# A change to a kernel

A Trainium2 kernel in raw Bass. Each change is traced through the code before it is run; then its result is given, and at the end why.

## The inputs

From the reference program:

~~~python
kernel_name = 'mk_prb_d1_jaxref_r4_9d404d'
_drawn_inputs = setup_inputs
def setup_inputs(seed: int=0):
    np.random.seed(seed)
    _w = jnp.asarray
    def _L0_attn_setup():
        import jax, jax.numpy as jnp
        import numpy as np
        B, S, HID = (1, 512, 1024)
        NH, NKV = (32, 8)
        HD = HID // NH
        GROUPS = NH // NKV
        ROPE_THETA = 10000.0
        def _rope_cos_sin(seq_len, head_dim, dtype=jnp.float32):
            inv_freq = 1.0 / ROPE_THETA ** (jnp.arange(0, head_dim, 2, dtype=jnp.float32) / head_dim)
            t = jnp.arange(seq_len, dtype=jnp.float32)
            freqs = jnp.outer(t, inv_freq)
            emb = jnp.concatenate([freqs, freqs], axis=-1)
            return (jnp.cos(emb).astype(dtype), jnp.sin(emb).astype(dtype))
        def _rotate_half(x):
            x1, x2 = jnp.split(x, 2, axis=-1)
            return jnp.concatenate([-x2, x1], axis=-1)
        def _apply_rope(x, cos, sin):
            return x * cos[None, None] + _rotate_half(x) * sin[None, None]
        key = jax.random.key(seed)
        k1, k2, k3, k4, k5 = jax.random.split(key, 5)
        return {'hidden_states': jax.random.normal(k1, (B, S, HID), jnp.float32), 'Wq': jax.random.normal(k2, (NH * HD, HID), jnp.float32) * 0.02, 'Wk': jax.random.normal(k3, (NKV * HD, HID), jnp.float32) * 0.02, 'Wv': jax.random.normal(k4, (NKV * HD, HID), jnp.float32) * 0.02, 'Wo': jax.random.normal(k5, (HID, NH * HD), jnp.float32) * 0.02}
    _L0_attn_in = _L0_attn_setup()
    def _L0_ffn_setup():
        import jax, jax.numpy as jnp
        import numpy as np
        B, S, D, O, E, R = (2, 1024, 1024, 1024, 8, 16)
        TOP_K = 2
        SCALING = 32.0 / 16.0
        key = jax.random.key(seed)
        k = jax.random.split(key, 6)
        x = jax.random.normal(k[0], (B, S, D), dtype=jnp.float32)
        W_base = jax.random.normal(k[1], (O, D), dtype=jnp.float32) * 0.02
        b_base = jax.random.normal(k[2], (O,), dtype=jnp.float32) * 0.02
        W_router = jax.random.normal(k[3], (E, D), dtype=jnp.float32) * 0.01
        lora_A = jax.random.normal(k[4], (E, R, D), dtype=jnp.float32) * (1.0 / np.sqrt(D))
        lora_B = jax.random.normal(k[5], (E, O, R), dtype=jnp.float32) * 0.02
        return {'x': x, 'W_base': W_base, 'b_base': b_base, 'W_router': W_router, 'lora_A': lora_A, 'lora_B': lora_B}
    _L0_ffn_in = _L0_ffn_setup()
    _d = {'L0_attn_hidden_states': _L0_attn_in['hidden_states'], 'L0_attn_Wq': _L0_attn_in['Wq'], 'L0_attn_Wk': _L0_attn_in['Wk'], 'L0_attn_Wv': _L0_attn_in['Wv'], 'L0_attn_Wo': _L0_attn_in['Wo'], 'L0_ffn_W_base': _L0_ffn_in['W_base'], 'L0_ffn_b_base': _L0_ffn_in['b_base'], 'L0_ffn_W_router': _L0_ffn_in['W_router'], 'L0_ffn_lora_A': _L0_ffn_in['lora_A'], 'L0_ffn_lora_B': _L0_ffn_in['lora_B']}
    _x0 = _d['L0_attn_hidden_states']
    _d['L0_attn_hidden_states'] = jax.random.normal(jax.random.fold_in(jax.random.key(seed), 1), (2, 2048, 1024), dtype=_x0.dtype)
    del _x0
    return _d
def setup_inputs(seed=0):
    import zlib
    import numpy as np
    out = dict(_drawn_inputs(seed))
    spreads = {}
    factors = {'L0_attn_Wq': 5.396, 'L0_attn_Wk': 4.622, 'L0_ffn_b_base': 3.438}
    for name, (base, spread) in spreads.items():
        noise = np.random.default_rng([zlib.crc32(name.encode()), seed]).standard_normal(out[name].shape)
        drawn = base * np.exp(spread * noise) if base else spread * noise
        out[name] = jnp.asarray(drawn.astype(out[name].dtype))
    for name, factor in factors.items():
        out[name] = (out[name] * factor).astype(out[name].dtype)
    return out
~~~

## The kernel

This version passes the check below. Parts that the changes do not touch are left out, as marked.

~~~python
from contextlib import ExitStack
import concourse.bass as bass
from concourse import mybir
F32 = mybir.dt.float32
F32R = mybir.dt.float32r
BF16 = mybir.dt.bfloat16
U32 = mybir.dt.uint32
ALU = mybir.AluOpType
ACT = mybir.ActivationFunctionType
AX = mybir.AxisListType
P = 128
BATCH, SEQ, HID = 2, 2048, 1024
NH, NKV, HD = 32, 8, 32
GQ = NH // NKV
HALF = HD // 2
EXPERTS, RANK = 8, 16
TOKENS = BATCH * SEQ
TILES = TOKENS // P
KT = HID // P
KVW = NKV * HD
QKVW = HID + 2 * KVW
BANK = 512
QKH = NH + NKV
FT = QKH * HD // P
GROUPS = BATCH * NKV
CH = SEQ // BANK
KTILES = SEQ // P
PER = BANK // P
EPS = 1e-5
SM_SCALE = float(HD) ** -0.5
LORA_SCALE = 2.0
MROW = 3 * HD
KROWS = MROW + 2
ADW = EXPERTS * RANK
ARW = ADW + EXPERTS
REST = 3 * P
FIRST = HID - 2 * REST
class Scope:
    def __init__(self, nc, ctx, tag):
        self.nc, self.ctx, self.tag = nc, ctx, tag
    def sb(self, name, shape, dtype):
        return self.ctx.enter_context(self.nc.sbuf_tensor(f"{self.tag}_{name}", shape, dtype))
    def ps(self, name, shape, dtype=F32):
        return self.ctx.enter_context(self.nc.psum_tensor(f"{self.tag}_{name}", shape, dtype))
    def sem(self, name):
        return self.ctx.enter_context(self.nc.semaphore(f"{self.tag}_{name}"))
def by_pairs(eng, count, tile):
    tile(0, 0)
    tile(1, 1)
    with eng.Fori(1, count // 2 - 1) as i:
        tile(2 * i, 0)
        tile(2 * i + 1, 1)
    tile(count - 2, 0)
    tile(count - 1, 1)
def before(n, k):
    return isinstance(n, int) and n < k
def wait_alone(eng, sem, value, waited):
    eng.wait_ge(sem, value)
    eng.sem_inc(waited, 1)
def three_passes(pe, out, sta_hi, sta_lo, mov_hi, mov_lo, first, last):
    pe.matmul(out, sta_hi, mov_hi, start=first, stop=False)
    pe.matmul(out, sta_hi, mov_lo, start=False, stop=False)
    return pe.matmul(out, sta_lo, mov_hi, start=False, stop=last)
def project_qkv(nc, x, wq, wk, wv, rope, ident_d, q_s, k_s, v_s):
    with ExitStack() as ctx:
        s = Scope(nc, ctx, "p1")
        NAT = 4
# ... lines 68 to 118 left out
        NW = len(weights)
        BANKS = QKVW // BANK
        heads_in = [(c * BANK // HD, min((c + 1) * BANK // HD, QKH)) for c in range(BANKS)]
        w_ps = [tp[:], qkv[:, 0:KT * P], ft[:, 0:KT * P]]
        WPS = len(w_ps)
# ... lines 124 to 127 left out
            def load(n, u):
                if not before(n, 2):
                    wait_alone(sp, tp_ok, n - 1, waited)
                sp.dma_start(x_t[:, u, :], x[bass.ds(n * P, P), :]).then_inc(x_in[u], 16)
# ... lines 132 to 138 left out
            load(1, 1)
            def store(n, u):
                toks = bass.ds(n * P, P)
                wait_alone(sp, v_ok, n + 1, waited)
                sp.dma_start(v_s[toks, :], v_t[:, u, :]).then_inc(v_out[u], 16)
                for half, f, ready in ((0, f_hi, fh_ok), (1, f_lo, fl_ok)):
                    wait_alone(sp, ready, n + 1, waited)
                    sp.dma_start(q_s[half, :, toks].rearrange("(f p) t -> p f t", p=P),
                                 f[:, 0:HID // P, :].bitcast(F32)).then_inc(f_out, 16)
                    sp.dma_start(k_s[half, :, toks].rearrange("(f p) t -> p f t", p=P),
                                 f[:, HID // P:FT, :].bitcast(F32)).then_inc(f_out, 16)
            load(2, 0)
            by_pairs(sp, TILES - 4, lambda n, u: (load(n + 3, 1 - u), store(n, u)))
            load(TILES - 1, 1)
            for n in range(TILES - 4, TILES):
                store(n, n % 2)
            sp.wait_ge(f_out, 64 * TILES)
            for u in range(2):
                sp.wait_ge(v_out[u], 16 * TILES // 2)
        @block.gpsimd
        def _(pool):
            pool.memset(minus_half[:], -0.5).then_inc(mh_ok, 1)
            pool.wait_ge(mh_ok, 1)
            def rstd_of(n, u):
                wait_alone(pool, agg_ok, n + 1, waited)
                pool.tensor_scalar(var_eps[:, u:u + 1], mean_var[:, u, 1:2], EPS, None, ALU.add).then_inc(eps_ok, 1)
                pool.wait_ge(eps_ok, n + 1)
                pool.tensor_tensor(rstd[:, u:u + 1], var_eps[:, u:u + 1], minus_half[:], ALU.pow).then_inc(rstd_ok, 1)
            def rotate(n, u):
                pool.wait_ge(cs_ok, BANKS * (n + 1))
                if not before(n, 1):
                    pool.wait_ge(ft_ok, n)
                pool.tensor_tensor(rot[:], by_cos[:].rearrange("p h d -> p (h d)"),
                                   by_sin[:].rearrange("p h d -> p (h d)"), ALU.add).then_inc(rot_ok, 1)
            rstd_of(0, 0)
            def tile(n, u):
                if not (isinstance(n, int) and n == TILES - 1):
                    rstd_of(n + 1, 1 - u)
                rotate(n, u)
            by_pairs(pool, TILES, tile)
        @block.scalar
        def _(act):
            for n, (_, _, col) in enumerate(weights):
                act.wait_ge(w_tp, n + 1)
                act.activation(w_hi[:, :, col:col + P], w_ps[n % WPS].rearrange("p (k c) -> p k c", k=KT),
                               ACT.Copy).then_inc(w_hi_ok, 1)
            def x_hi(n, u):
                act.wait_ge(tp_ok, n + 1)
                if not before(n, 2):
                    act.wait_ge(mm_ok, BANKS * (n - 1))
                act.activation(xt_hi[:, u].rearrange("p k c -> p (k c)"), tp[:], ACT.Copy).then_inc(xh_ok, 1)
            def v_copy(n, u):
                act.wait_ge(cs_ok, BANKS * (n + 1))
                if not before(n, 2):
                    act.wait_ge(v_out[u], 8 * (n - u))
                act.activation(v_t[:, u, :], qkv[:, HID + KVW:QKVW], ACT.Copy).then_inc(v_ok, 1)
            def f_hi_copy(n):
                act.wait_ge(ft_ok, n + 1)
                if not before(n, 1):
                    act.wait_ge(f_out, 64 * n)
                act.activation(f_hi[:].rearrange("p f c -> p (f c)"), ft[:, 0:FT * P], ACT.Copy).then_inc(fh_ok, 1)
            x_hi(0, 0)
            def tile(n, u):
                if not before(n, 1):
                    f_hi_copy(n - 1)
                if not (isinstance(n, int) and n == TILES - 1):
                    x_hi(n + 1, 1 - u)
                v_copy(n, u)
            by_pairs(act, TILES, tile)
            f_hi_copy(TILES - 1)
        @block.tensor
        def _(pe):
            pe.wait_ge(consts_in, 16)
            for n in range(NW):
                pe.wait_ge(w_in[n % NAT], 16 * (n // NAT + 1))
                if n >= WPS:
                    pe.wait_ge(w_hi_ok, n - WPS + 1)
                    pe.wait_ge(w_lo_ok, n - WPS + 1)
                for k in range(KT):
                    mm = pe.transpose(w_ps[n % WPS][:, k * P:(k + 1) * P], w_nat[:, n % NAT, k * P:(k + 1) * P], ident[:])
                mm.then_inc(w_tp, 1)
            def turn_x(n, u):
                pe.wait_ge(xn_ok, n + 1)
                if before(n, 1):
                    pe.wait_ge(w_hi_ok, NW)
                    pe.wait_ge(w_lo_ok, NW)
                else:
                    pe.wait_ge(xh_ok, n)
                    pe.wait_ge(xl_ok, n)
                for k in range(KT):
                    mm = pe.transpose(tp[:, k * P:(k + 1) * P], x_t[:, u, k * P:(k + 1) * P], ident[:])
                mm.then_inc(tp_ok, 1)
            def products(n, u, c):
                if c == 0:
                    pe.wait_ge(xh_ok, n + 1)
                    pe.wait_ge(xl_ok, n + 1)
                if not before(n, 1):
                    pe.wait_ge(cs_ok, BANKS * (n - 1) + c + 1)
                    if c == BANKS - 1:
                        pe.wait_ge(v_ok, n)
                cols = slice(c * BANK, (c + 1) * BANK)
                for k in range(KT):
                    mm = three_passes(pe, qkv[:, cols], xt_hi[:, u, k, :], xt_lo[:, u, k, :],
                                      w_hi[:, k, cols], w_lo[:, k, cols], k == 0, k == KT - 1)
                mm.then_inc(mm_ok, 1)
            def turn_f(n):
                pe.wait_ge(rot_ok, n + 1)
                if not before(n, 1):
                    pe.wait_ge(fh_ok, n)
                    pe.wait_ge(fl_ok, n)
                for f in range(FT):
                    mm = pe.transpose(ft[:, f * P:(f + 1) * P], rot[:, f * P:(f + 1) * P], ident[:])
                mm.then_inc(ft_ok, 1)
            turn_x(0, 0)
            def tile(n, u):
                products(n, u, 0)
                if not before(n, 1):
                    turn_f(n - 1)
                products(n, u, 1)
                if not (isinstance(n, int) and n == TILES - 1):
                    turn_x(n + 1, 1 - u)
                products(n, u, 2)
            by_pairs(pe, TILES, tile)
            turn_f(TILES - 1)
        @block.vector
        def _(dve):
            def split_weights(n):
                col = weights[n][2]
                dve.wait_ge(w_hi_ok, n + 1)
                dve.tensor_tensor(w_lo[:, :, col:col + P], w_ps[n % WPS].rearrange("p (k c) -> p k c", k=KT),
                                  w_hi[:, :, col:col + P].bitcast(F32), ALU.subtract).then_inc(w_lo_ok, 1)
            def normalise(n, u):
                dve.wait_ge(x_in[u], 8 * (n - u) + 16)
                for c in range(HID // BANK):
                    dve.bn_stats(bn[:, u, c, :], x_t[:, u, c * BANK:(c + 1) * BANK]).then_inc(bn_ok, 1)
                wait_alone(dve, bn_ok, 2 * n + 2, waited)
                dve.bn_aggr(mean_var[:, u, :], bn[:, u].rearrange("p c s -> p (c s)")).then_inc(agg_ok, 1)
                dve.wait_ge(agg_ok, n + 1)
                dve.wait_ge(rstd_ok, n + 1)
                dve.tensor_scalar(x_t[:, u, :], x_t[:, u, :], mean_var[:, u, 0:1], rstd[:, u:u + 1],
                                  ALU.subtract, ALU.mult).then_inc(xn_ok, 1)
            def x_lo(n, u):
                dve.wait_ge(xh_ok, n + 1)
                dve.tensor_tensor(xt_lo[:, u].rearrange("p k c -> p (k c)"), tp[:],
                                  xt_hi[:, u].rearrange("p k c -> p (k c)").bitcast(F32),
                                  ALU.subtract).then_inc(xl_ok, 1)
            def rotary(n, u, c):
                h0, h1 = heads_in[c]
                dve.wait_ge(mm_ok, BANKS * n + c + 1)
                if c == 0 and not before(n, 1):
                    dve.wait_ge(rot_ok, n)
                q = qkv[:, h0 * HD:h1 * HD].rearrange("p (h d) -> p h d", d=HD)
                table = rope_t[:, bass.ds(n, 1), :]
                wide = lambda a, b: table[:, :, a:b].broadcast_to([P, h1 - h0, b - a])
                dve.tensor_tensor(by_cos[:, h0:h1, :], q, wide(0, HD), ALU.mult)
                dve.tensor_tensor(by_sin[:, h0:h1, 0:HALF], q[:, :, HALF:HD], wide(HD, HD + HALF), ALU.mult)
                dve.tensor_tensor(by_sin[:, h0:h1, HALF:HD], q[:, :, 0:HALF], wide(HD + HALF, 2 * HD),
                                  ALU.mult).then_inc(cs_ok, 1)
            def f_lo_sub(n):
                dve.wait_ge(fh_ok, n + 1)
                dve.tensor_tensor(f_lo[:].rearrange("p f c -> p (f c)"), ft[:, 0:FT * P],
                                  f_hi[:].rearrange("p f c -> p (f c)").bitcast(F32), ALU.subtract).then_inc(fl_ok, 1)
            for n in range(NW):
                if n == NW - 2:
                    normalise(0, 0)
                split_weights(n)
            x_lo(0, 0)
            dve.wait_ge(rope_in, 16)
            def tile(n, u):
                if not (isinstance(n, int) and n == TILES - 1):
                    normalise(n + 1, 1 - u)
                rotary(n, u, 0)
                if not before(n, 1):
                    f_lo_sub(n - 1)
                rotary(n, u, 1)
                if not (isinstance(n, int) and n == TILES - 1):
                    x_lo(n + 1, 1 - u)
                rotary(n, u, 2)
            by_pairs(dve, TILES, tile)
            f_lo_sub(TILES - 1)
def max_banks(i):
    banks = [("whole", i, h, c) for c in range(i // PER) for h in range(GQ)]
    per = PER // (i % PER + 1)
    return banks + [("part", i, h, per) for h in range(0, GQ, per)]
def step_banks(c, j):
    a = j - PER * c
    if a < 0:
        return [("whole", c, j, h, 1) for h in range(GQ)]
    per = {0: 1, 1: 2, 2: GQ}.get(a)
    banks = [("rest", c, j, h, per) for h in range(0, GQ, per)] if per else []
    return banks + [("diagonal", c, j, 0, GQ)]
STEPS = [(c, j) for c in range(CH) for j in range(PER * (c + 1))]
NS = len(STEPS)
FIRST_STEP = [STEPS.index((c, 0)) for c in range(CH)]
LAST = [STEPS.index((c, PER * (c + 1) - 1)) for c in range(CH)]
BANKS = [(t, bank) for t, (c, j) in enumerate(STEPS) for bank in step_banks(c, j)]
NB = len(BANKS)
ENDS = [max(b for b in range(NB) if BANKS[b][0] == t) for t in range(NS)]
STARTS = [min(b for b in range(NB) if BANKS[b][0] == t) for t in range(NS)]
RING = 3
NP = 8
CHAIN = 6
def max_order():
    uses, due = [], []
    for i in range(KTILES):
        for bank in max_banks(i):
            uses.append(bank)
            if due and due[0][0] == len(uses):
                uses.append(("turn", due.pop(0)[1]))
        if i % PER == PER - 1:
            due.append((len(uses) + CHAIN, i // PER))
    return uses + [("turn", c) for _, c in due]
ORDER = max_order()
N_USES = len(ORDER)
N_PIECES = sum(use[0] != "turn" for use in ORDER)
assert N_USES % RING == 0
def count(kind, n):
    return sum((use[0] == "turn") == (kind == "turn") for use in ORDER[:n])
def piece_done(i):
    return 1 + max(count("piece", n) for n, use in enumerate(ORDER) if use[0] != "turn" and use[1] == i)
def take_after(i):
    end = 1 + max(n for n, use in enumerate(ORDER) if use[0] != "turn" and use[1] == i)
    return min(n for n in range(end, N_USES) if ORDER[n][0] != "turn") if i < KTILES - 1 else end - 1
LARGEST_AFTER = {take_after(i): i for i in range(KTILES)}
def q_from(t):
    c, j = STEPS[t]
    return max(0, j - PER * c) * P
def sum_schedule():
    added, summed = {}, {}
    for c in range(CH):
        for j in range(0, PER * (c + 1), PER):
            t = STEPS.index((c, j))
            for k in range(1, PER):
                added[t + k] = t
            summed.setdefault(min(NS - 1, t + PER + 2 + (c == CH - 1)), []).append(t)
    return added, summed
ADDED, SUMMED = sum_schedule()
ADDS = sorted(ADDED)
SUMS = [x for t in sorted(SUMMED) for x in SUMMED[t]]
EVENTS = [e for t in range(NS) for e in [("weigh", t)] + [("sum", x) for x in SUMMED.get(t, [])]]
NE = len(EVENTS)
CHUNK_SUMS = [[x for x in SUMS if STEPS[x][0] == c] for c in range(CH)]
LOADS = 7
def weighed(t):
    return EVENTS.index(("weigh", t)) + 1
def summed(t):
    return EVENTS.index(("sum", t)) + 1
def left(t):
    taken = [weighed(t)]
    if t in SUMS:
        taken.append(summed(t))
    if t in ADDED:
        taken.append(summed(ADDED[t]))
    return max(taken)
def wait_after_start(eng, sem, value):
    if not (isinstance(value, int) and value <= 0):
        eng.wait_ge(sem, value)
class Plan:
    LOAD, SWITCH, DRAIN, WAKE, LEAD = 105, 88, 190, 50, 0.62
    LATENCY = {"sp": {"maxima": 2000, "load": 5000}}
    def __init__(self):
        self.orders = {"pe": [], "act": [], "dve": [], "pool": [], "sp": []}
        self.free = dict.fromkeys(("act", "dve", "pool", "sp"), 0.0)
        self.queue = {e: [] for e in self.free}
        self.blocked, self.done = [], {}
        self.now = self.last_start = 0.0
        self.mode = "full"
        self.at = {"max": 0, "logits": 0, "value": 0}
        self.ends = {"max": GROUPS * N_USES, "logits": GROUPS * NB, "value": GROUPS * NE}
        for c in range(CH):
            self.post("sp", ("load", 0, c), 4060, [("load", 0, c - 1)] if c else [])
            self.post("sp", ("load", 1, c), 4060, [("maxima", 0, c)])
        while any(self.at[k] < self.ends[k] for k in self.at):
            self.serve(self.now)
            kind = self.choose()
            if kind:
                self.issue(kind)
            else:
                starts = [max(q[0][0] + self.WAKE, self.free[e]) for e, q in self.queue.items() if q]
                self.now = max(self.now + 1, min(starts))
        self.serve(float("inf"))
        assert not self.blocked
    def ready(self, needs):
        return max([self.done[x] for x in needs] + [0.0]) if all(x in self.done for x in needs) else None
    def post(self, engine, work, cost, needs):
        self.blocked.append((engine, work, cost, needs))
        self.unblock()
    def unblock(self):
        for item in [x for x in self.blocked if self.ready(x[3]) is not None]:
            self.blocked.remove(item)
            engine, work, cost, needs = item
            q = self.queue[engine]
            q.append((self.ready(needs), len(self.done), work, cost))
            q.sort(key=lambda x: x[0:2])
    def finish(self, work, time):
        self.done[work] = time
        self.unblock()
    def serve(self, until):
        while True:
            starts = [(max(q[0][0] + self.WAKE, self.free[e]), e) for e, q in self.queue.items() if q]
            if not starts or min(starts)[0] > until:
                return
            start, e = min(starts)
            _, _, work, cost = self.queue[e].pop(0)
            self.free[e] = start + cost
            self.orders[e].append(work)
            self.finish(work, start + cost + self.LATENCY.get(e, {}).get(work[0], 0))
    def needs(self, kind):
        if kind == "max":
            k = self.at[kind]
            g, n = divmod(k, N_USES)
            use = ORDER[n]
            need = [("bank", *divmod(k - RING, N_USES))] if k >= RING else []
            if use[0] == "turn":
                return need + [("bank", g, take_after(PER * use[1] + PER - 1))]
            return need + ([("load", g, use[1] // PER)] if use[1] % PER == 0 else [])
        if kind == "logits":
            k = self.at[kind]
            g, b = divmod(k, NB)
            t, (_, c, j, _, _) = BANKS[b]
            return ([("exp", *divmod(k - RING, NB))] if k >= RING else []) + ([("maxima", g, c)] if j == 0 else [])
        g, e = divmod(self.at[kind], NE)
        what, t = EVENTS[e]
        c, j = STEPS[t]
        chunk_before = divmod(CH * g + c - 1, CH)
        if what == "weigh":
            return [("exp", g, ENDS[t])] + ([("take", *chunk_before)] if j == 0 and g + c else [])
        added = [x for x in ADDS if ADDED[x] == t]
        return ([("add", g, added[-1])] if added else []) + (
            [("norm", *chunk_before)] if t == CHUNK_SUMS[c][0] and g + c else [])
    def behind(self, kind):
        name, per = ("bank", N_USES) if kind == "max" else ("exp", NB)
        ks = range(max(0, self.at[kind] - RING), self.at[kind])
        return sum(self.done.get((name, *divmod(k, per)), self.now + 1) > self.now for k in ks)
    def choose(self):
        can = {}
        for kind in self.at:
            if self.at[kind] < self.ends[kind]:
                time = self.ready(self.needs(kind))
                if time is not None:
                    can[kind] = max(self.now, max(time, self.last_start) + self.LOAD)
        if self.at["max"] / N_USES - self.at["logits"] / NB > self.LEAD:
            can.pop("max", None)
        can = {k for k, time in can.items() if time <= min(can.values()) + 20}
        fed = {k: self.behind(k) for k in ("max", "logits")}
        feed = [k for k in fed if k in can]
        if "value" in can:
            full = min(fed.values()) == RING
            go_on = self.mode == "values" and all(fed[k] for k in feed)
            if full or go_on or not feed:
                return "value"
        return min(feed, key=fed.get) if feed else None
    def run(self, kind, parts):
        for n, (mode, cost) in enumerate(parts):
            start = self.now + self.SWITCH * (mode != self.mode)
            if n == 0:
                start = max(start, max(self.ready(self.needs(kind)), self.last_start) + self.LOAD)
            self.mode, self.last_start, self.now = mode, start, start + cost
        return self.now + self.DRAIN
    def issue(self, kind):
        def full(cols):
            return "full", max(109, 0.453 * cols)
        if kind == "max":
            g, n = divmod(self.at[kind], N_USES)
            use = ORDER[n]
            if use[0] == "turn":
                end, c = self.run(kind, [("turn", 109)] * PER), use[1]
                self.finish(("turned", g, c), end)
                self.post("act", ("high", g, n), 590, [("turned", g, c)])
                self.post("dve", ("bank", g, n), 670, [("high", g, n)])
                self.post("sp", ("maxima", g, c), 1160, [("bank", g, n)])
            else:
                _, i, _, x = use
                wide = BANK if use[0] == "whole" else (i % PER + 1) * P
                heads = 1 if use[0] == "whole" else x
                end = self.run(kind, [full(wide)] * heads + ([full(x * P)] if use[0] == "part" else []))
                self.finish(("found", g, n), end)
                self.post("dve", ("bank", g, n), 150 + 1.045 * heads * wide + 145 * (n in LARGEST_AFTER), [("found", g, n)])
            self.orders["pe"].append(("max", g, n))
        elif kind == "logits":
            g, b = divmod(self.at[kind], NB)
            t, (what, c, j, _, per) = BANKS[b]
            cols = per * (BANK - q_from(t) - P) if what == "rest" else BANK
            self.finish(("logits", g, b), self.run(kind, [full(cols)] * (1 + (what == "diagonal"))))
            slot = divmod(NS * g + t - NP, NS)
            needs = [("logits", g, b)] + ([("exp", *divmod(NB * g + b - 1, NB))] if g + b else [])
            if b == STARTS[t] and slot[0] >= 0:
                needs.append(("value", slot[0], left(slot[1]) - 1))
            self.post("act", ("exp", g, b), 169 + 0.846 * cols, needs)
            if b == ENDS[t] and t in ADDED:
                free = ("value", g, weighed(ADDED[t]) - 1) if t == ADDED[t] + 1 else ("add", g, t - 1)
                a = len(ADDS) * g + ADDS.index(t)
                last = [("add", (a - 1) // len(ADDS), ADDS[(a - 1) % len(ADDS)])] if a else []
                self.post("pool", ("add", g, t), 60 + 2.2 * GQ * (BANK - q_from(t)), [("exp", g, b), free] + last)
            self.orders["pe"].append(("logits", g, b))
        else:
            g, e = divmod(self.at[kind], NE)
            what, t = EVENTS[e]
            c, n = STEPS[t][0], CH * g + STEPS[t][0]
            self.finish(("value", g, e), self.run(kind, [("values", 1.667 * (BANK - q_from(t)))]))
            if what == "weigh" and t in LAST:
# ... lines 540 to 550 left out
def attention(nc, q_s, k_s, v_s, ident_d, mask_d, o_s):
    with ExitStack() as ctx:
# ... lines 553 to 560 left out
        v_st = [s.sb(f"v_st{u}", [P, KTILES, HD], F32) for u in range(2)]
        probs = s.sb("probs", [P, NP, GQ, BANK], F32)
        mx = s.sb("mx", [P, PER, GQ, CH], F32)
        stage = s.sb("stage", [P, 2 * PER, P], F32)
# ... lines 565 to 619 left out
            def turned(g, c):
                cols = slice(c * BANK, (c + 1) * BANK)
                wait_alone(sp, turn_used, CH * g + c + 1, waited)
                for row, m in ((MROW, m_hi), (MROW + 1, m_lo)):
                    sp.dma_start(q_st[g % 2][row:row + 1, :, cols].bitcast(F32),
                                 m[:, c % 2, :].bitcast(F32)).then_inc(m_in[c % 2], 16)
            def store(g, c):
                batch, kv = g // NKV, g % NKV
                toks = bass.ds(batch * SEQ + c * BANK, BANK)
                for half, o, ready in ((0, o_hi, oh_ok), (1, o_lo, ol_ok)):
                    wait_alone(sp, ready, CH * g + c + 1, waited)
                    sp.dma_start(o_s[half, bass.ds(kv * P, P), toks],
                                 o[:, c % 2, :].bitcast(F32)).then_inc(o_out[c % 2], 16)
# ... lines 633 to 642 left out
        def _(pool):
# ... lines 644 to 649 left out
            def halves(g, c):
                n = CH * g + c
                wait_alone(pool, norm_ok, n + 1, waited)
                wait_after_start(pool, o_out[c % 2], 32 * (CH // 2 * g + c // 2))
                pool.tensor_copy(o_hi[:, c % 2, :], o_n[:, c % 2, :]).then_inc(oh_ok, 1)
                pool.wait_ge(oh_ok, n + 1)
                pool.tensor_tensor(o_lo[:, c % 2, :], o_n[:, c % 2, :], o_hi[:, c % 2, :].bitcast(F32),
                                   ALU.subtract).then_inc(ol_ok, 1)
            def add(g, t):
                base, q0 = ADDED[t], q_from(t)
                total = probs[:, base % NP, :, q0:BANK]
                wait_alone(pool, p_ok, NB * g + ENDS[t] + 1, waited)
                if t == base + 1:
                    pool.wait_ge(v_ok, NE * g + weighed(base))
                else:
                    pool.wait_ge(add_ok, len(ADDS) * g + ADDS.index(t))
                pool.tensor_tensor(total, total, probs[:, t % NP, :, q0:BANK], ALU.add).then_inc(add_ok, 1)
            for kind, g, n in plan["pool"]:
                if kind == "add":
# ... lines 669 to 672 left out
        def _(act):
            def take_high(g, n):
                c = ORDER[n][1]
                wait_after_start(act, m_in[c % 2], 32 * (CH // 2 * g + c // 2))
                act.wait_ge(sm_ok, N_USES * g + n + 1)
                act.activation(m_hi[:, c % 2, :], sm[0:GQ, n % RING, :], ACT.Copy).then_inc(m_hi_ok, 1)
            def exponential(g, b):
                t, (kind, c, j, h, per) = BANKS[b]
                q0 = q_from(t)
                if kind == "diagonal":
                    out = probs[:, t % NP, :, q0:q0 + P]
                    src = st[:, b % RING, :].rearrange("p (h q) -> p h q", h=GQ)
                elif kind == "rest":
                    out = probs[:, t % NP, h:h + per, q0 + P:BANK]
                    src = st[:, b % RING, 0:per * (BANK - q0 - P)].rearrange("p (h q) -> p h q", h=per)
                else:
                    out, src = probs[:, t % NP, h, :], st[:, b % RING, :]
                act.wait_ge(st_ok, NB * g + b + 1)
                if b == STARTS[t]:
                    old = NE * g + left(t - NP) if t >= NP else NE * (g - 1) + left(t - NP + NS)
                    wait_after_start(act, v_ok, old)
                act.activation(out, src, ACT.Exp, scale=SM_SCALE).then_inc(p_ok, 1)
            def take_o(g, c):
                n = CH * g + c
                wait_after_start(act, norm_ok, n - 1)
                act.wait_ge(v_ok, NE * g + weighed(LAST[c]))
                act.activation(o_raw[:, c % 2, :], o_ps[:], ACT.Copy).then_inc(o_left, 1)
# ... lines 700 to 707 left out
        def _(pe):
# ... lines 709 to 769 left out
            def weigh(t, out, sta, first, last):
                q0 = q_from(t)
                for h in range(GQ):
                    mm = pe.matmul(out[h * HD:(h + 1) * HD, q0:BANK], sta, probs[:, t % NP, h, q0:BANK],
                                   start=first, stop=last)
                return mm
            def values(g, t):
                c, j = STEPS[t]
                pe.wait_ge(p_ok, NB * g + ENDS[t] + 1)
                if j == 0:
                    wait_after_start(pe, o_left, CH * g + c)
                weigh(t, o_ps, v_st[g % 2][:, j, :], j == 0, t in LAST).then_inc(v_ok, 1)
            def sums(g, t):
                c = STEPS[t][0]
                mine = CHUNK_SUMS[c]
                if t == mine[0]:
                    wait_after_start(pe, norm_ok, CH * g + c)
                into = [k for k, add in enumerate(ADDS) if ADDED[add] == t]
                if into:
                    pe.wait_ge(add_ok, len(ADDS) * g + into[-1] + 1)
                weigh(t, sum_ps, ones[:], t == mine[0], t == mine[-1]).then_inc(v_ok, 1)
# ... lines 791 to 805 left out
            def largest(g, i):
                slots = i // PER + 1
                dve.wait_ge(piece_used, N_PIECES * g + piece_done(i))
                dve.tensor_reduce(stage[:, i % (2 * PER), 0:GQ], mx[:, i % PER, :, 0:slots], AX.X, ALU.max,
                                  negate=True).then_inc(stage_ok, 1)
            def take(g, n):
                kind, i, h, x = ORDER[n]
                if kind == "whole":
                    src, out = sm[:, n % RING, :], mx[:, i % PER, h, x:x + 1]
                else:
                    src = sm[:, n % RING, 0:x * (i % PER + 1) * P].rearrange("p (h k) -> p h k", h=x)
                    out = mx[:, i % PER, h:h + x, i // PER:i // PER + 1]
                dve.wait_ge(sm_ok, N_USES * g + n + 1)
                dve.tensor_reduce(out, src, AX.X, ALU.max).then_inc(piece_used, 1)
                if n in LARGEST_AFTER:
                    largest(g, LARGEST_AFTER[n])
            def low(g, n):
                c = ORDER[n][1]
                dve.wait_ge(m_hi_ok, CH * g + c + 1)
                dve.tensor_tensor(m_lo[:, c % 2, :], sm[0:GQ, n % RING, :], m_hi[:, c % 2, :].bitcast(F32),
                                  ALU.subtract).then_inc(turn_used, 1)
# ... lines 827 to 846 left out
def output(nc, x, wo, wb, bias, w_router, lora_a, lora_b, ident_d, iota_d, o_s, out):
    with ExitStack() as ctx:
# ... lines 849 to 888 left out
        NAT = len(nat)
# ... lines 890 to 918 left out
        GATE_STEPS = 7
# ... lines 920 to 926 left out
        NW = len(weights)
        w_ps = [tp[:]] + [acc[:, u, 0:2, :].rearrange("p b c -> p (b c)") for u in range(2)]
        WPS = len(w_ps)
# ... lines 930 to 940 left out
            def load_x(n, u):
                if before(n, 2):
                    sp.wait_ge(w_tp, max(range(n, NW, NAT)) + 1)
                else:
                    wait_alone(sp, tp_ok, n - 1, waited)
                sp.dma_start(x_t[:, u, :], x[bass.ds(n * P, P), :]).then_inc(x_in[u], 16)
            def load_o(n, u):
                if not before(n, 2):
                    wait_alone(sp, acc_ok, n - 1, waited)
                for half, o in ((0, o_hi), (1, o_lo)):
                    sp.dma_start(o[:, u].bitcast(F32),
                                 o_s[half, :, bass.ds(n * P, P)].rearrange("(k p) t -> p k t", p=P)
                                 ).then_inc(o_in[u], 16)
            def store(n, u):
                wait_alone(sp, out_ok, n + 1, waited)
                sp.dma_start(out[bass.ds(n * P, P), :], res[:, u, :]).then_inc(out_in[u], 16)
# ... lines 957 to 969 left out
            def tile(n, u):
                pool.wait_ge(x_in[u], 8 * (n - u) + 16)
                if before(n, 2):
                    pool.wait_ge(w_tp, NW + n)
                else:
                    pool.wait_ge(out_in[u], 8 * (n - u))
                pool.tensor_tensor(res[:, u, :], x_t[:, u, :], bias_t[:], ALU.add).then_inc(res_ok, 1)
                wait_alone(pool, var_ok, n + 1, waited)
                pool.tensor_scalar(var_eps[:, u:u + 1], mean_var[:, u, 1:2], EPS, None, ALU.add).then_inc(eps_ok, 1)
                pool.wait_ge(eps_ok, n + 1)
                pool.tensor_tensor(rstd[:, u:u + 1], var_eps[:, u:u + 1], minus_half[:], ALU.pow).then_inc(rstd_ok, 1)
# ... lines 981 to 993 left out
            def x_hi(n, u):
                act.wait_ge(tp_ok, n + 1)
                if not before(n, 2):
                    act.wait_ge(acc_ok, n - 1)
                act.activation(xt_hi[:, u].rearrange("p k c -> p (k c)"), tp[:], ACT.Copy).then_inc(xh_ok, 1)
            x_hi(0, 0)
            def tile(n, u):
                act.wait_ge(gap_ok, n + 1)
                act.activation(e_gap[:], gap[:], ACT.Exp).then_inc(e_ok, 1)
                if not (isinstance(n, int) and n == TILES - 1):
                    x_hi(n + 1, 1 - u)
                act.wait_ge(ht_ok, n + 1)
                if not before(n, 1):
                    act.wait_ge(acc_ok, n)
                act.activation(hgt_hi[:], tp[:, 0:P], ACT.Copy).then_inc(hgt_ok, 1)
# ... lines 1009 to 1040 left out
            def base_products(u, b):
                width = FIRST + ARW if b == 0 else REST
                col = 0 if b == 0 else columns[b].start + ARW
                for k in range(KT):
                    mm = three_passes(pe, acc[:, u, b, 0:width], xt_hi[:, u, k, :], xt_lo[:, u, k, :],
                                      wb_hi[:, k, col:col + width], wb_lo[:, k, col:col + width],
                                      k == 0, b == 0 and k == KT - 1)
                return mm
            def o_products(u, b):
                cols = columns[b]
                for k in range(KT):
                    three_passes(pe, acc[:, u, b, 0:cols.stop - cols.start], o_hi[:, u, k, :], o_lo[:, u, k, :],
                                 wo_hi[:, k, cols], wo_lo[:, k, cols], b == 0 and k == 0, False)
# ... lines 1054 to 1090 left out
            def normalise(n, u):
                dve.wait_ge(x_in[u], 8 * (n - u) + 16)
                for c in range(HID // BANK):
                    dve.bn_stats(bn[:, u, c, :], x_t[:, u, c * BANK:(c + 1) * BANK]).then_inc(bn_ok, 1)
                wait_alone(dve, bn_ok, 2 * n + 2, waited)
                dve.bn_aggr(mean_var[:, u, :], bn[:, u].rearrange("p c s -> p (c s)")).then_inc(var_ok, 1)
                dve.wait_ge(var_ok, n + 1)
                dve.wait_ge(rstd_ok, n + 1)
                dve.wait_ge(res_ok, n + 1)
                dve.tensor_scalar(x_t[:, u, :], x_t[:, u, :], mean_var[:, u, 0:1], rstd[:, u:u + 1],
                                  ALU.subtract, ALU.mult).then_inc(xn_ok, 1)
            def x_lo(n, u):
                dve.wait_ge(xh_ok, n + 1)
                dve.tensor_tensor(xt_lo[:, u].rearrange("p k c -> p (k c)"), tp[:],
                                  xt_hi[:, u].rearrange("p k c -> p (k c)").bitcast(F32),
                                  ALU.subtract).then_inc(xl_ok, 1)
            def route(n, u):
                step = 0
                def then(ins):
                    nonlocal step
                    step += 1
                    ins.then_inc(gate_ok, 1)
                    wait_alone(dve, gate_ok, GATE_STEPS * n + step, waited)
# ... lines 1114 to 1137 left out
            def finish(n, u):
                dve.wait_ge(acc_ok, n + 1)
                first = res[:, u, 0:FIRST]
                rest = res[:, u, FIRST:HID].rearrange("p (b c) -> p b c", c=REST)
                dve.tensor_tensor(first, acc[:, u, 0, 0:FIRST], first, ALU.add)
                dve.tensor_tensor(rest, acc[:, u, 1:3, 0:REST], rest, ALU.add).then_inc(out_ok, 1)
# ... lines 1144 to 1147 left out
            def tile(n, u):
                if not before(n, 1):
                    finish(n - 1, 1 - u)
                last = isinstance(n, int) and n == TILES - 1
                if not last:
                    normalise(n + 1, 1 - u)
                route(n, u)
                if not last:
                    x_lo(n + 1, 1 - u)
                dve.wait_ge(hgt_ok, n + 1)
                dve.tensor_tensor(hgt_lo[:], tp[:, 0:P], hgt_hi[:].bitcast(F32), ALU.subtract).then_inc(hgl_ok, 1)
            by_pairs(dve, TILES, tile)
            finish(TILES - 1, 1)
def build(nc, ins, out):
    def scratch(name, shape):
        return nc.dram_tensor(name, shape, F32, kind="Internal").ap()
# ... lines 1164 to 1174 left out
def constants():
# ... lines 1176 to 1182 left out
    return {
        "rope": np.ascontiguousarray(np.tile(row, (BATCH, 1)).reshape(TILES, P, 2 * HD).transpose(1, 0, 2)),
        "ident": np.eye(P, dtype=np.float32),
        "masks": np.stack([hidden, hidden.T], axis=1).astype(np.float32),
        "iota": np.tile(np.arange(EXPERTS, dtype=np.float32), (P, 1)),
    }
def kernel(**inputs):
# ... lines 1190 to 1194 left out
    for name, value in {**inputs, **constants()}.items():
        a = np.ascontiguousarray(value)
        arrays[f"in_{name}"] = a
        ins[name] = nc.dram_tensor(f"in_{name}", a.shape, mybir.dt.from_np(a.dtype), kind="ExternalInput").ap()
    out = nc.dram_tensor("out_dram", (BATCH, SEQ, HID), F32, kind="ExternalOutput").ap()
# ... lines 1200 to 1203 left out
~~~

## The check

Each version is built for the chip and then run in the instruction-level simulator with its race detector on. The run must end, and the outputs must be finite and agree with the reference within bounds. A version can fail by a data race, a semaphore race, a deadlock, NaN or inf, wrong values, a read of memory that it has not written, or a refusal by the build. The simulator fills memory that was never written with NaN and refuses most reads of bytes that still belong to an earlier tile.

## Change 1, to the kernel above

~~~diff
--- before.py
+++ after.py
@@ -336,7 +336,7 @@
 ENDS = [max(b for b in range(NB) if BANKS[b][0] == t) for t in range(NS)]
 STARTS = [min(b for b in range(NB) if BANKS[b][0] == t) for t in range(NS)]
 RING = 3
-NP = 8
+NP = 10
 CHAIN = 6
 def max_order():
     uses, due = [], []
~~~

### Trace

1. One hunk: `NP = 8` becomes `NP = 10`. It sets the slot dimension of `probs` (`[P, NP, GQ, BANK]`), each `t % NP` index into it, `t - NP` in `exponential`, and `NS * g + t - NP` in `Plan.issue`. No PSUM tile, semaphore or other shape is named by it. The instruction orders in `plan` may shift.

2. Space. One slot is 4 * 512 * 4 = 8192 bytes per partition, so `probs` grows from 65536 to 81920 bytes. Printed neighbours: `v_st` 2 * 2048 = 4096, `mx` 256, `stage` 4096. The declarations of `q_st`, `k_st`, the `m_*` and `o_*` tiles are left out. Their uses suggest `q_st` as two tiles of GQ * SEQ * 4 = 32768 bytes, and `k_st` plausibly two of 8192. `m_hi` and `m_lo` index `[c % 2, 512]`, 4096 each; `o_raw`, `o_n`, `o_hi`, `o_lo` are 4096 each. Running sum: 65536 + 16384 + 4096 + 81920 + 256 + 4096 + 8192 + 16384 = 196864 bytes, plus constants and a reciprocal tile of a few KiB: about 197 to 201 KiB at most. The Trainium skill's SBUF page gives about 208 KiB usable. An estimate with room, but not a proof, because declarations are hidden.

3. Does the slot ring close across groups? `STEPS` has 4 + 8 + 12 + 16 = 40 entries, so NS = 40. For t >= 10 the previous holder of slot t % 10 is t - 10. For t < 10 it is step t + 30 of group g-1, and (t + 30) % 10 = t. 40 is a multiple of 10, so `t - NP + NS` names the true previous holder. Example: t = 3, g = 1 writes slot 3 and waits for `left(33)` of group 0, which was in slot 3. For g = 0 and t = 3 the value is NE * (-1) + left(33) <= 0, so `wait_after_start` skips it: first use of the slot.

4. Is a slot overwritten while Pool or PE still reads it? Take t = 14 and previous holder 4. Step 4 is c = 1, j = 0, a base: `left(4)` is the later of weighed(4) and summed(4). `sums` waits `add_ok` up to `into[-1]`, the addition of step 7, so summed(4) implies that all Pool accesses to slots 4 to 7 ended. For t = 15, holder 5 is added: `summed(ADDED[5])` is taken, covering Pool's read. `v_ok` is raised on the last matmul of each event, and matmuls complete in program order. The ScalarE wait sits at `b == STARTS[t]`, ahead of every exp of that step. Closed for the last trip too: t = 39 waits on step 29.

5. Do base and added steps collide modulo 10? A base and its three followers are consecutive, e.g. 8, 9, 10, 11 in slots 8, 9, 0, 1. `add` indexes `base % NP` and `t % NP` separately, so wrapping inside a quartet is harmless. With 8 slots quartets never wrapped; no line needs contiguous slots, since `weigh` takes one `t % NP`.

6. Is any region read that was not written? Step t with q0 = 384 writes `q0:BANK`, and `weigh` and `add` read from the same q0. New slots 8 and 9 are first written by steps 8 and 9, whose values wait for `p_ok` through `ENDS[t]`. Nothing stale is read.

7. Deadlock through the changed plan? The plan's exp need is ("value", slot[0], left(slot[1]) - 1), the same event as the device wait. The old distance of 8 already exceeded the sum delay: base t is summed after the weigh of t + 6, or t + 7 in chunk 3. Step t + 10 needs it, so the cycle is looser. Bank reuse (`RING`), `take` before the next j = 0 and `norm` before new sums are all modelled. `take_o` also waits `norm_ok` for n - 1, the norm two chunks back; its sums end several steps earlier in PE's order. The norm posting lies in lines left out.

8. Can logits running two steps further ahead break the `q_st[g % 2]` reloads? The load function's waits are left out. Values of group g imply its exps through `p_ok`, which imply its logits through `st_ok`; a reload guarded by any of those stays safe. The m rows ride behind `turn_used` with `m_in` guarding `m_hi` reuse, independent of NP.

9. Operands: of the `probs` strides only the partition row grows, and each access stays within one slot of 8192 bytes. No new engine or dtype.

10. Weighing: the riskiest access is exp writing a slot of a previous group, closed by `t - NP + NS` with 40 divisible by 10 and by `left`. What remains is the unseen allocation total and the regenerated order. The forecast is that the version passes; a build refusal for space would be the first alternative.

Verdict before the run: it passes the check (chance of passing: 82 in 100).

### Result

The version passed the check.

## Why change 1 passed

A near version failed with a data race:

~~~text
RaceCondition: Single-core race (core 0)
WRITE(p2_probs) without proper synchronization with prior op READ(p2_probs) which is PE instruction #3639, but this WRITE is only synchronized with PE instructions through #3638.
Prior Instruction I-11502 :  PE Matmult wait:S[p2_p_ok]>=134 out=[dt.float32@p2_o_set:[[512, 32], [1, 512]]] in=[dt.float32@p2_probs_set:[[18432, 128], [1, 512]], dt.float32@p2_v_st0_set+384:[[512, 128], [1, 32]]] start_tensor_calc=False stop_tensor_calc=False tile_size=(128, 32) tile_position=(0, 0) 
[cut]
~~~

From that version to this one:

~~~diff
--- before.py
+++ after.py
@@ -337,5 +337,5 @@
 STARTS = [min(b for b in range(NB) if BANKS[b][0] == t) for t in range(NS)]
 RING = 3
-NP = 9
+NP = 10
 CHAIN = 6
 def max_order():
~~~

The easiest place to break is the reuse of a `probs` slot across groups. `exponential` writes slot `t % NP`, and for early steps waits only for `left(t - NP + NS)` of the previous group. That names the slot's last holder only if NS is a multiple of NP. `STEPS` has 4 + 8 + 12 + 16 = 40 entries. With NP = 10, step 0 waits on step 30, also in slot 0, so the wait covers its readers.

With NP = 9, step 0 of the next group waits on step 31, which sits in slot 4, while slot 0 was last held by step 36. The message fits. The banks before step 36 number 129 and it has 5, so its wait is `p_ok` >= 134. Offset 384, counted in elements, is j = 12 of `v_st0`, and the row of 18432 elements is 9 * 2048. `left(31)` is `summed(28)`, the event right before `weigh` of step 36. This matches synchronisation through #3638 with the read at #3639. The write is cut off; it is likely the first exp of step 0 in group 1. The rule comes from the code's slot arithmetic, and the message confirms it.

On a chip. No chip run of this version is shown, and a pass in the simulator leaves that open.

The trace in hindsight. The forecast was right. Step 3 decided it: 40 is a multiple of 10, so the cross-group wait names the true holder. Step 4 added that `left` covers PE's sums and Pool's additions.

Step 2's own sum of 196864 bytes is 192.25 KiB, before the unseen constants. That step rested on left-out declarations, and the pass settles that the build found space. Step 7's norm posting and step 8's reload waits were also unseen; the pass shows no deadlock or race there in the simulator. The other recounted numbers hold: NS = 40, the sum delays of 6 and 7 steps (except base 36, which `min(NS - 1, ...)` caps at step 39, a shorter delay), and step 39 waiting on step 29.

To carry over. When a ring's depth changes and its reuse wait is computed as "this step minus the depth, plus the steps per group", check that the steps per group are a multiple of the new depth; otherwise the wait names a different slot's holder at the group boundary.
